# A change to a kernel

A Trainium2 kernel in raw Bass. Each change is traced through the code before it is run; then its result is given, and at the end why.

## The inputs

From the reference program:

~~~python
kernel_name = 'mk_cond_resid_d4_seqx_r8_c07b4d'
~~~

The reference program's inputs, by name, type and shape:

~~~text
x: float32 [32, 32, 256]
itok_B_1_198: int32 [32]
itok_B_0_6: int32 [32]
itok_Bx257_0_4111: int32 [32, 257]
itok_B_37_3939: int32 [32]
itok_B_0_15: int32 [32]
L0_cond_weights: float32 [200, 32, 32]
L1_cond_W: float32 [256, 256]
L1_cond_A: float32 [8, 16, 256]
L1_cond_Bm: float32 [8, 256, 16]
L1_cond_scalings: float32 [8]
L2_cond_Wq: float32 [256, 256]
L2_cond_Wk: float32 [128, 256]
L2_cond_Wv: float32 [128, 256]
L2_cond_Wo: float32 [256, 256]
L2_cond_q_norm_scale: float32 [32]
L2_cond_k_norm_scale: float32 [32]
L2_cond_k_blocks: float32 [4112, 4, 16, 32]
L2_cond_v_blocks: float32 [4112, 4, 16, 32]
L3_cond_W: float32 [16, 256, 256]
L3_cond_b: float32 [16, 256]
~~~

## The kernel

This version passes the check below. Parts that the changes do not touch are left out, as marked.

~~~python
from contextlib import ExitStack
import numpy as np
import concourse.bass as bass
from concourse import mybir
from concourse.alu_op_type import AluOpType as ALU
ACT = mybir.ActivationFunctionType
AX = mybir.AxisListType
F32 = mybir.dt.float32
BF16 = mybir.dt.bfloat16
I32 = mybir.dt.int32
P = 128
B, T, D = 32, 32, 256
KC = D // P
B4 = P // T
NT = B // B4
H, G, HD = 8, 4, 32
GS = H // G
KV = G * HD
BLOCK, WINDOW, NBLK = 16, 128, 257
SLOTS = 257
NPOOL = 16 * NBLK
SCALE = float(D) ** -0.5
EPS = 1e-6
THETA = 10000.0
ADAPTERS, RANK = 8, 16
EXPERTS = 16
NCOND = 200
KEYS = 160
KB = KEYS - P
WB = 11
WROWS = WB * BLOCK
SEQ_U = 11
UNITS = [(0, 11), (11, 11), (22, 10)]
NW = 3
NWI = B * NW
NEW0 = 0
WIN0 = NEW0 + B * T
NROWS = WIN0 + B * WROWS
BIG = 1e30
TURN, PV = 6, 7
KEEP_O, PROJECT, KEEP_X3, LAYER3, RESULT = (PV + i for i in (1, 1, 2, 2, 3))
TAIL = RESULT + 1
AHEAD = 10
TWO_PI_HI = 6.28125
TWO_PI_MID = 0.0019350051879882812
TWO_PI_LO = 2 * np.pi - TWO_PI_HI - TWO_PI_MID
ROUND = 12582912.0
PI_SAFE = 3.1415925
EARLY = ("unit_seq", "unit_blk", "unit_row", "wr_seq", "wr_blk", "wr_row", "in_tile", "quad", "inv")
LATE = ("ident",)
class Columns:
    def __init__(self):
        p = np.arange(P)
        r = lambda a: np.broadcast_to(np.asarray(a, np.float32), (P, len(a)))
        c = lambda a: np.asarray(a, np.float32).reshape(P, -1)
        half = HD // 2
        inv = (np.float32(1.0) / np.power(np.float32(THETA), np.arange(half, dtype=np.float32) / np.float32(half)))
        parts = {
            "ident": np.eye(P),
            "iota": r(np.arange(KEYS)),
            "inv": r(inv.astype(np.float32)),
            "quad": c([[q // T == j for j in range(B4)] for q in p]),
            "in_tile": c(p % T),
            "unit_seq": c([[q // WB == j for j in range(SEQ_U)] for q in p]),
            "unit_blk": c(p % WB),
            "unit_row": c([[min(u * SEQ_U + q // WB, B - 1) * SLOTS for u in range(3)] for q in p]),
            "wr_seq": c([[q // NW == j for j in range(B)] for q in p]),
            "wr_blk": c(p % NW),
            "wr_row": c(np.minimum(p // NW, B - 1) * SLOTS),
            "wr_off": c([[BLOCK * (q % NW) + o for o in range(BLOCK)] for q in p]),
            "wr_new": c(p // NW * T + NEW0 + 1),
            "later": c([[i < q for i in range(NWI)] for q in p]),
            "win_row": c([[WIN0 + q * WROWS + x + 1 for x in range(WROWS)] for q in p]),
            "adapter": c(p // RANK),
        }
        self.at, self.data, n = {}, [], 0
        parts = {**{k: parts[k] for k in EARLY}, **{k: v for k, v in parts.items() if k not in EARLY}}
        for k, v in parts.items():
            v = np.asarray(v, np.float32)
            if k == LATE[0]:
                self.early = n
            self.at[k] = (n, n + v.shape[1])
            self.data.append(v)
            n += v.shape[1]
        self.width = n
        self.data = np.ascontiguousarray(np.concatenate(self.data, 1), np.float32)
def program(nc, x, cond, adapter_idx, table, kv_lens, expert_ids, W0, W1, A1, B1, s1, Wq, Wk, Wv, Wo, q_norm, k_norm,
# ... lines 88 to 90 left out
    def sb(name, shape, dt=F32):
        return ctx.enter_context(nc.sbuf_tensor(name, shape, dt))
    def sem(name):
        return ctx.enter_context(nc.semaphore(name))
    with ctx:
        mix_rows = nc.dram_tensor("mix_rows", [B * T, T], F32).ap()
        kv_rows = nc.dram_tensor("kv_rows", [NROWS, 2 * KV], F32).ap()
        cst = sb("cst", [P, cols.width])
        def C(name, parts=P, a=0, b=None):
            lo, hi = cols.at[name]
            return cst[0:parts, lo + a:(hi if b is None else lo + b)]
# ... lines 102 to 104 left out
        natA = sb("natA", [P, D])
# ... lines 106 to 110 left out
        AT = sb("AT", [P, KC, P])
        BT = sb("BT", [P, D])
# ... lines 113 to 116 left out
        mix = sb("mix", [P, NT, P])
# ... lines 118 to 159 left out
        pos = sb("pos", [P, NT])
        ang = sb("ang", [P, NT, 2, HD // 2])
        turns = sb("turns", [P, NT, 2, HD // 2])
        trig = sb("trig", [P, NT, 2, HD // 2])
        ns = sb("ns", [P, 2, 2, HD])
        rot = sb("rot", [P, 2, 2, NT, HD])
        hi = sb("hi", [P, B])
        sel8 = sb("sel8", [P, NT, B4])
        mask = sb("mask", [P, B, KEYS], BF16)
        kvA_own = sb("kvA", [P, B // 2, 2 * KV])
        over_blkp = blkp[:, :, :].rearrange("p i c -> p (i c)").rearrange("p (b c) -> p b c", c=2 * KV)
        kvA = lambda b, c: kvA_own[:, b, c] if b < B // 2 else over_blkp[:, b - B // 2, c]
        kvB_own = sb("kvB", [P, NT // 2, 2 * KV])
        VBD = xin[:, 0:4, :].rearrange("p n c -> p (n c)").rearrange("p (g b c) -> p g b c", g=2, b=B4)
        kvB = lambda g, c: kvB_own[:, g, c] if g < NT // 2 else xin[:, g, c]
        KT = sb("KT", [P, 2, B4, KEYS])
        QBD = sb("QBD", [P, 2, B4, G, GS * T])
        S = sb("S", [P, 2, 2, KEYS])
        pr = sb("pr", [P, 2, 2, B4, KEYS])
        prB = sb("prB", [P, 2, 2, B4, KB])
        nb = sb("nb", [P, 4, 2])
        rs = sb("rs", [P, 8, 2])
        ri = sb("ri", [P, 8, 2])
        PTA = sb("PTA", [P, 3, 2, P])
        PTB = sb("PTB", [P, 2, 2, P])
        oT = sb("oT", [P, 2, B4, GS, T])
        x3T = sb("x3T", [P, 2, KC, P])
        NE = 8
        We_own = sb("We", [P, NE // 2, KC, D])
        over_kvn = kvn[:, :, :].rearrange("p n c -> p (n c)").rearrange("p (e c o) -> p e c o", e=NE // 2, c=KC)
        We = lambda b: (We_own if b % NE < NE // 2 else over_kvn)[:, b % (NE // 2), :, :]
        be = sb("be", [P, 2, D])
        res = nat[:, :, 0, :]
        over_kvA = kvA_own[:, :, :].rearrange("p b c -> p (b c)").rearrange("p (i c) -> p i c", i=2)
        blk_src = [blk[:, 0, :], blk[:, 1, :], blk[:, 2, :], over_kvA[:, 0, :], over_kvA[:, 1, :],
                   kvn[:, :, :].rearrange("p n c -> p (n c)")]
        blk_dst = [blkp[:, 0, :], blkp[:, 1, :], QBD[:, :, :, :, :].rearrange("p i b g c -> p (i b g c)"),
                   We_own[:, :, :, :].rearrange("p e c o -> p (e c o)"), blk[:, 2, :], over_kvA[:, 0, :]]
        bank = [ctx.enter_context(nc.psum_tensor(f"bank{i}", [P, 512], F32)) for i in range(8)]
        s_cst0 = sem("cst_early_loaded")
        s_cst, s_lens, s_cond, s_adp, s_ids, s_x = (sem(f"{n}_loaded") for n in ("cst", "lens", "cond", "adp", "ids", "x"))
        s_scal, s_norms, s_wo_l, s_wop = (sem(n) for n in ("scal_loaded", "norms_loaded", "wo_loaded", "wo_permuted"))
        s_w1, s_ab, s_kvw, s_qw = sem("w1_loaded"), sem("ab_loaded"), sem("kvw_loaded"), sem("qw_loaded")
        s_set = sem("constants_set")
        s_ix = sem("index_step")
        s_tidx, s_tab = sem("table_index_ready"), sem("table_read")
        s_mixg, s_mixs, s_mixw = sem("mix_gathered"), sem("mix_in_scratch"), sem("mix_loaded")
        s_kn, s_ksin, s_qn, s_qsin, s_pb = (sem(n) for n in ("k_scaled", "k_sines_ready", "q_scaled", "q_sines_ready", "tail_probs_ready"))
        s_bl = [sem(f"blocks_loaded{i}") for i in range(6)]
        s_perm = [sem(f"blocks_permuted{i}") for i in range(6)]
        s_winw = [sem(f"window_written{i}") for i in range(6)]
        s_neww = sem("new_rows_written")
        s_diag, s_brd, s_inr, s_cnt, s_val, s_nrow, s_rowf, s_rowT, s_rowi = (
            sem(n) for n in ("diagonals_ready", "blocks_broadcast", "writers_ready", "overwrites_counted", "valid_ready",
                             "new_row_found", "key_rows_ready", "key_rows_turned", "key_rows_int"))
        s_wt, s_wtA, s_wtD = sem("weights_turned"), sem("weights_kept_act"), sem("weights_kept_dve")
        s_mix = sem("mix_ready")
        s_l0, s_x1A, s_x1D = sem("mix_done"), sem("x1_kept_act"), sem("x1_kept_dve")
        s_xa, s_xas, s_l1, s_x2 = sem("down_done"), sem("down_kept"), sem("layer1_done"), sem("x2_kept")
        s_am = sem("adapter_mask_ready")
        s_kvp, s_kvk, s_qp, s_qk = sem("kv_projected"), sem("kv_kept"), sem("q_projected"), sem("q_kept")
        s_an, s_tr, s_rt = sem("angles_ready"), sem("trig_ready"), sem("rotation_ready")
        s_ss, s_rt2, s_nstep, s_kready, s_qready = (
            sem(n) for n in ("sums_ready", "roots_ready", "norm_step", "k_ready", "q_ready"))
        s_hi, s_dist, s_mask = sem("middles_ready"), sem("distances_ready"), sem("masks_ready")
        dist = lambda g: pr[:, g % 2, g // 2 % 2, :, :]
        s_kvA = [sem(f"kvA_loaded{i}") for i in range(B)]
        s_kvB = [sem(f"kvB_loaded{i}") for i in range(NT)]
        s_kt, s_kta, s_ktb, s_qt = sem("k_turned"), sem("kA_kept"), sem("kB_kept"), sem("q_kept_diagonal")
        s_qz, s_vbd = sem("q_diagonal_zeroed"), sem("v_diagonal_ready")
        s_sc, s_mx, s_exp, s_ri, s_pn = (sem(n) for n in (
            "scores_ready", "max_ready", "exp_ready", "inverse_ready", "probs_ready"))
        s_pt, s_pts, s_pv, s_ot = sem("probs_turned"), sem("probs_kept"), sem("pv_done"), sem("o_kept")
        s_wo, s_x3, s_l3, s_res = sem("wo_done"), sem("x3_kept"), sem("layer3_done"), sem("result_ready")
        s_we = [sem(f"expert_loaded{i}") for i in range(NE)]
        s_be = [sem(f"expert_bias_loaded{i}") for i in range(2)]
        s_out = [sem(f"output_written{i}") for i in range(2)]
        k_heads = lambda h: kvn[:, 4 * h:4 * h + 4, 0:KV].rearrange("p n (h e) -> p n h e", e=HD)
        q_heads = lambda h: qn[:, 4 * h:4 * h + 4, :].rearrange("p n (h e) -> p n h e", e=HD)
        of_half = lambda t, h: t[:, 4 * h:4 * h + 4, :].rearrange("p n (h e) -> p n h e", e=HD)
        k_sq, k_sin = (lambda h: of_half(ksq, h)), (lambda h: of_half(ksn, h))
        q_sq, q_cos, q_sin = (lambda h: of_half(qsq, h)), (lambda h: of_half(qcs, h)), (lambda h: of_half(qsn, h))
        table_of = lambda j, k, h, nh: rot[:, j, k, 4 * h:4 * h + 4, :].unsqueeze(2).broadcast_to([P, 4, nh, HD])
        turned = lambda m: m // B4 * (B4 + 1) + m % B4 + 2
        block = ctx.enter_context(nc.Block())
        pool_k = k_blocks.rearrange("n g o d -> n (g o d)")
        pool_v = v_blocks.rearrange("n g o d -> n (g o d)")
        LOADS = [(u, kv) for u in range(3) for kv in range(2)]
        def permutation(i):
            n = UNITS[LOADS[i][0]][1] * WB
            return (blk_src[i][0:n, :].rearrange("p (g o d) -> p g o d", g=G, o=BLOCK),
                    blk_dst[i][0:n, :].rearrange("p (o g d) -> p g o d", o=BLOCK, g=G))
        out_rows = out.rearrange("b t d -> (b t) d").rearrange("(n p) d -> n p d", p=P)
        @block.sync
        def _(sp):
            sp.dma_start(cond_i[:, :], cond.unsqueeze(1)).then_inc(s_cond, 16)
            sp.dma_start(lens_i[:, 0:B], kv_lens.partition_broadcast(P)).then_inc(s_lens, 16)
            sp.dma_start(cst[:, 0:cols.early], consts[:, 0:cols.early]).then_inc(s_cst0, 16)
# ... lines 258 to 310 left out
        def _(pool):
# ... lines 312 to 324 left out
            for oc in range(KC):
                pool.tensor_copy(wo_s[:, oc, :].rearrange("p (s g d) -> p g s d", s=GS, g=G),
                                 nat[:, oc, 3, :].rearrange("p (g s d) -> p g s d", g=G, s=GS)).then_inc(s_wop, 1)
            pool.wait_ge(s_tab, 64)
            def load_blocks(i):
                u, kv = LOADS[i]
                n = UNITS[u][1] * WB
                pool.indirect_dma_start(out=blk_src[i][0:n, :], out_offset=None, in_=(pool_k, pool_v)[kv],
                                        in_offset=bass.IndirectOffsetOnAxis(ap=tab_i[0:n, u:u + 1], axis=0)).then_inc(s_bl[i], 16)
# ... lines 334 to 337 left out
            for i in (0, 1):
                src, dst = permutation(i)
                pool.wait_ge(s_bl[i], 16)
                pool.tensor_copy(dst, src).then_inc(s_perm[i], 1)
            pool.wait_ge(s_winw[2], 16)
            pool.memset(QBD[:, :, :, :, :], 0.0).then_inc(s_qz, 1)
            for h in range(2):
                pool.wait_ge(s_kn, h + 1)
                pool.tensor_tensor(k_sin(h), k_heads(h), table_of(1, 1, h, G), ALU.mult).then_inc(s_ksin, 1)
            def gather_b(g):
                pool.indirect_dma_start(out=kvB(g, slice(0, 2 * KV)), out_offset=None, in_=kv_rows,
                                        in_offset=bass.IndirectOffsetOnAxis(ap=rowB[:, g:g + 1], axis=0)) \
                    .then_inc(s_kvB[g], 16)
            def gather_a(b):
                if b % B4 == 0:
                    gather_b(b // B4)
                pool.indirect_dma_start(out=kvA(b, slice(0, 2 * KV)), out_offset=None, in_=kv_rows,
                                        in_offset=bass.IndirectOffsetOnAxis(ap=rowA[:, b:b + 1], axis=0)).then_inc(s_kvA[b], 16)
            pool.wait_ge(s_l0, 4)
            pool.wait_ge(s_rowi, 5)
            for i in range(6):
                pool.wait_ge(s_winw[i], 16)
            pool.wait_ge(s_neww, 32)
            for b in range(AHEAD):
                gather_a(b)
            pool.wait_ge(s_cst0, 16)
            for n in range(B + 2):
                if n % B4 == 3 and n // B4 < NT:
                    g = n // B4
                    pool.wait_ge(s_kvB[g], 16)
                    if g >= 2:
                        pool.wait_ge(s_pv, B4 * (g - 1))
                    pool.tensor_tensor(VBD[:, g % 2, :, :],
                                       kvB(g, slice(KV, 2 * KV)).unsqueeze(1).broadcast_to([P, B4, KV]),
                                       C("quad").unsqueeze(2).broadcast_to([P, B4, KV]), ALU.mult).then_inc(s_vbd, 1)
                if n >= 2:
                    k = n - 2
                    pool.wait_ge(s_ri, k + 1)
                    pool.tensor_tensor(prB[:, k // B4 % 2, :, k % B4, :], pr[:, k // B4 % 2, :, k % B4, P:KEYS],
                                       ri[:, k % 8, :].unsqueeze(2).broadcast_to([P, 2, KB]), ALU.mult).then_inc(s_pb, 1)
                if n + AHEAD < B:
                    gather_a(n + AHEAD)
        @block.scalar
        def _(act):
            act.dma_start(cst[:, cols.early:], consts[:, cols.early:]).then_inc(s_cst, 16)
            act.dma_start(natA[:, :], A1.rearrange("n r d -> (n r) d")).then_inc(s_ab, 16)
            for oc in range(KC):
                act.dma_start(natB[:, oc, :].rearrange("p (n r) -> p n r", r=RANK),
                              B1[:, oc * P:(oc + 1) * P, :].rearrange("n o r -> o n r")).then_inc(s_ab, 16)
            act.dma_start(adp_i[:, :], adapter_idx.partition_broadcast(P)).then_inc(s_adp, 16)
            act.dma_start(scal[:, :], s1.unsqueeze(1).broadcast_to([ADAPTERS, RANK])).then_inc(s_scal, 16)
            for j, w in enumerate((q_norm, k_norm)):
                act.dma_start(ns[:, j, 0, :], w.partition_broadcast(P)).then_inc(s_norms, 16)
            act.dma_start(ids_i[:, :], expert_ids.unsqueeze(0)).then_inc(s_ids, 16)
            act.dma_start(nat[:, :, 3, :], Wo.rearrange("(c p) d -> p c d", p=P)).then_inc(s_wo_l, 16)
            def keep_weights(nth, src, dst):
                act.wait_ge(s_wt, nth)
                act.copy(dst[:, :, :], bank[src][:, :].rearrange("p (c o) -> p c o", c=2)).then_inc(s_wtA, 1)
            keep_weights(1, 0, W1T)
            for h in range(2):
# ... lines 398 to 400 left out
            for i in (2, 3):
                src, dst = permutation(i)
                act.wait_ge(s_bl[i], 16)
                act.copy(dst, src).then_inc(s_perm[i], 1)
            keep_weights(4, 2, WkvT)
            def distances(g):
                if g == 0:
                    act.wait_ge(s_hi, 1)
                if g >= 4:
                    act.wait_ge(s_mask, g - 3)
                for j in range(B4):
                    act.activation(dist(g)[:, j, :], C("iota"), ACT.Square, bias=hi[:, B4 * g + j:B4 * g + j + 1]) \
                        .then_inc(s_dist, 1)
# ... lines 414 to 417 left out
            act.wait_ge(s_cst0, 16)
            act.wait_ge(s_cst, 16)
            distances(0)
            distances(1)
            act.wait_ge(s_perm[5], 1)
            for t in range(NT // 2):
# ... lines 424 to 427 left out
                if t % 2:
                    h = t // 2
                    act.wait_ge(s_ss, h + 1)
                    act.activation(rstdk[:, 4 * h:4 * h + 4, :], ssk[:, 4 * h:4 * h + 4, :], ACT.Sqrt,
                                   bias=eps[:, 0:1], scale=1.0 / HD).then_inc(s_rt2, 1)
                    distances(2 + h)
            act.wait_ge(s_perm[0], 1)
            act.wait_ge(s_perm[1], 1)
            act.wait_ge(s_winw[4], 16)
            for t in range(NT // 2):
# ... lines 438 to 441 left out
                if t % 2:
# ... lines 443 to 447 left out
                    act.activation(rstd[:, 4 * h:4 * h + 4, :], ssq[:, 4 * h:4 * h + 4, :], ACT.Sqrt,
                                   bias=eps[:, 0:1], scale=1.0 / HD).then_inc(s_rt2, 1)
                    if h == 0:
                        distances(4)
                        distances(5)
            act.activation(warm[:, 1:2], eps[:, 0:1], ACT.Exp)
            def keep_q(g):
                act.wait_ge(s_kt, 2 * g + 2)
                if g >= 2:
                    act.wait_ge(s_sc, B4 * (g - 1))
                act.copy(KT[:, g % 2, :, P:KEYS], bank[2][:, 0:P].rearrange("p (b r) -> p b r", b=B4)).then_inc(s_ktb, 1)
                if g == 0:
                    act.wait_ge(s_qz, 1)
                for k in range(G):
                    q = slice(HD * k, HD * k + HD)
                    act.copy(QBD[q, g % 2, :, k, :].rearrange("p b (s t) -> p s b t", s=GS),
                             bank[2][q, P:P + 2 * P].rearrange("p (s b t) -> p s b t", s=GS, b=B4)).then_inc(s_qt, 1)
            def keep_probs(seq):
                g, j = divmod(seq, B4 + 1)
                act.wait_ge(s_pt, seq + 1)
                if j == 0:
                    if g >= 2:
                        act.wait_ge(s_pv, B4 * (g - 1))
                    dst = PTB[:, g % 2, :, :]
                else:
                    m = B4 * g + j - 1
                    if m >= 3:
                        act.wait_ge(s_pv, m - 2)
                    dst = PTA[:, m % 3, :, :]
                act.copy(dst, bank[5 + seq % 2][:, 0:2 * P].rearrange("p (u r) -> p u r", u=2)).then_inc(s_pts, 1)
            keep_q(0)
            for n in range(B + TURN):
                if n < B:
                    act.wait_ge(s_mx, 2 * n + 2)
                    if n >= 2 * B4:
                        m = n - 2 * B4
                        act.wait_ge(s_pt, turned(m))
                        act.wait_ge(s_pb, m + 1)
                    for u in range(2):
                        act.activation(pr[:, n // B4 % 2, u, n % B4, :], S[:, n % 2, u, :], ACT.Exp,
                                       bias=nb[:, n % 4, u:u + 1], scale=-1.0,
                                       accum_out=rs[:, n % 8, u:u + 1]).then_inc(s_exp, 1)
                if n % B4 == 1 and n // B4 + 1 < NT:
                    keep_q(n // B4 + 1)
                m = n - TURN
                if m >= 0:
                    if m % B4 == 0:
                        keep_probs(turned(m) - 2)
                    keep_probs(turned(m) - 1)
        @block.vector
        def _(dve):
            ix = [0]
            def step(ins):
                ix[0] += 1
                ins.then_inc(s_ix, 1)
                dve.wait_ge(s_ix, ix[0])
            tt, ts, stt, cp = dve.tensor_tensor, dve.tensor_scalar, dve.scalar_tensor_tensor, dve.tensor_copy
            dve.wait_ge(s_lens, 16)
            dve.wait_ge(s_set, 3)
# ... lines 507 to 525 left out
            step(tt(hi[:, :], lens[:, 0:B], first[:, 0:B], ALU.subtract))
            ts(hi[:, :], hi[:, :], -1.0, (WINDOW - 1) / 2, ALU.mult, ALU.add).then_inc(s_ix, 1)
            ix[0] += 1
            dve.wait_ge(s_ix, ix[0])
# ... lines 530 to 534 left out
            for k in range(2):
                tt(ang[:, :, k, :], pos[:, :].unsqueeze(2).broadcast_to([P, NT, HD // 2]),
                   C("inv").unsqueeze(1).broadcast_to([P, NT, HD // 2]), ALU.mult).then_inc(s_ix, 1)
            ix[0] += 2
            dve.wait_ge(s_ix, ix[0])
# ... lines 540 to 549 left out
            def masks(g):
                dve.wait_ge(s_dist, B4 * (g + 1))
                ts(mask[:, B4 * g:B4 * g + B4, :], dist(g), (WINDOW / 2) ** 2, -BIG, ALU.is_ge, ALU.mult).then_inc(s_mask, 1)
            dve.wait_ge(s_wt, 2)
            cp(AT[:, :, :], bank[1][:, 0:D].rearrange("p (c o) -> p c o", c=KC)).then_inc(s_wtD, 1)
            cp(BT[:, :], bank[1][:, D:2 * D]).then_inc(s_wtD, 1)
            for h in range(2):
                n4 = slice(4 * h, 4 * h + 4)
                dve.wait_ge(s_mixw, 16)
                dve.wait_ge(s_cst, 16)
                for t in range(4 * h, 4 * h + 4):
                    tt(mix[:, t, :].rearrange("p (q d) -> p q d", q=B4),
                       mixw[:, t, :].unsqueeze(1).broadcast_to([P, B4, T]),
                       C("quad").unsqueeze(2).broadcast_to([P, B4, T]), ALU.mult).then_inc(s_ix, 1)
                ix[0] += 4
                dve.wait_ge(s_ix, ix[0])
                tt(mix[:, n4, :], mix[:, n4, :], ident.unsqueeze(1).broadcast_to([P, 4, P]), ALU.add).then_inc(s_mix, 1)
            dve.wait_ge(s_adp, 16)
            dve.wait_ge(s_scal, 16)
            step(cp(amask[:, :], adp_i[:, :]))
            ts(amask[:, :], amask[:, :], C("adapter"), scal[:, 0:1], ALU.is_equal, ALU.mult).then_inc(s_am, 1)
            def scale_down(h):
                dve.wait_ge(s_xa, h + 1)
                tt(xaT[:, 512 * h:512 * h + 512].rearrange("p (b t) -> p b t", t=T),
                   bank[2 + h][:, :].rearrange("p (b t) -> p b t", t=T),
                   amask[:, 16 * h:16 * h + 16].unsqueeze(2).broadcast_to([P, 16, T]), ALU.mult).then_inc(s_xas, 1)
            def residual(k):
                oc, h = k % 2, k // 2
                dve.wait_ge(s_l1, k + 1)
                if k == 0:
                    dve.wait_ge(s_x1A, 2)
                    dve.wait_ge(s_x1D, 2)
                tt(x2T[:, oc, 512 * h:512 * h + 512], bank[(4, 5, 6, 0)[k]][:, :],
                   x1T[:, oc, 512 * h:512 * h + 512], ALU.add).then_inc(s_x2, 1)
            def permute(i, source_of):
                src, dst = permutation(i)
                dve.wait_ge(s_bl[i], 16)
                dve.wait_ge(s_perm[source_of], 1)
                cp(dst, src).then_inc(s_perm[i], 1)
            dve.wait_ge(s_tab, 64)
            for u in range(4):
                n = UNITS[u][1] * WB if u < 3 else NWI
                cp(tab[0:n, u:u + 1], tab_i[0:n, u:u + 1]).then_inc(s_ix, 1)
            ix[0] += 4
            dve.wait_ge(s_ix, ix[0])
            for u in range(4):
                n = UNITS[u][1] * WB if u < 3 else NWI
                ts(diag[0:n, u, 0:n], C("ident", n, 0, n), tab[0:n, u:u + 1], None, ALU.mult).then_inc(s_diag, 1)
            for h in range(2):
                dve.wait_ge(s_l0, 2 * h + 2)
                cp(x1T[:, 1, 512 * h:512 * h + 512], bank[(6, 1)[h]][:, :]).then_inc(s_x1D, 1)
            step(tt(sel[0:NWI, 0, 0:B], slot[0:NWI, 3, 0:B], C("wr_seq", NWI), ALU.mult))
            step(dve.tensor_reduce(pick[0:NWI, 4:5], sel[0:NWI, 0, 0:B], AX.X, ALU.add))
# ... lines 603 to 607 left out
            stt(later[0:NWI, :], bank[7][0:NWI, B * WB:B * WB + NWI], tab[0:NWI, 3:4], C("later", NWI),
                ALU.is_equal, ALU.mult).then_inc(s_inr, 1)
            ts(hit[0:NWI, :], bank[7][0:NWI, 0:B * WB], tab[0:NWI, 3:4], None, ALU.is_equal).then_inc(s_inr, 1)
            dve.wait_ge(s_am, 1)
            scale_down(0)
            dve.wait_ge(s_cnt, 1)
            step(stt(wr[0:NWI, 1, :], bank[7][0:NWI, 448:448 + BLOCK], 0.0, wr[0:NWI, 2, :], ALU.is_equal, ALU.mult))
            tt(wr[0:NWI, 3, :], wr[0:NWI, 1, :], wr[0:NWI, 0, :], ALU.mult).then_inc(s_val, 1)
            scale_down(1)
            step(tt(sel[0:B, 1, 0:B], slot[0:B, 1, 0:B], C("ident", B, 0, B), ALU.mult))
# ... lines 618 to 625 left out
            for k in (1, 2, 3):
                ts(bits[0:B, k:k + 1], bits[0:B, k:k + 1], 1.0 / (1 << k), None, ALU.mult).then_inc(s_ix, 1)
            ix[0] += 3
            dve.wait_ge(s_ix, ix[0])
# ... lines 630 to 633 left out
            for kc in range(KC):
                cp(WqT[:, kc, :, :].rearrange("p s (g d) -> p s g d", g=G),
                   bank[3][:, kc * D:(kc + 1) * D].rearrange("p (g s d) -> p s g d", g=G, s=GS)).then_inc(s_wtD, 1)
            dve.wait_ge(s_nrow, 1)
            step(stt(rows[:, 0, :], bank[7][0:B, 0:WROWS], 0.0, C("win_row", B), ALU.is_equal, ALU.mult))
# ... lines 639 to 654 left out
            for j in range(2):
                for k in range(2):
                    for hf in range(2):
                        e = slice(HD // 2 * hf, HD // 2 * hf + HD // 2)
                        tt(rot[:, j, k, :, e], trig[:, :, 1 - k, :],
                           ns[:, j, k, e].unsqueeze(1).broadcast_to([P, NT, HD // 2]), ALU.mult).then_inc(s_rt, 1)
            dve.wait_ge(s_rt, 8)
            nstep = [0]
            def nlink(ins):
                nstep[0] += 1
                ins.then_inc(s_nstep, 1)
                dve.wait_ge(s_nstep, nstep[0])
            def norm_rotate(j, h, nh, heads, sq, cosp, sinp, ss, rr, kept, scaled, sin_done, done):
                def sums():
                    dve.wait_ge(s_kvk if j else s_qk, kept)
                    dve.tensor_reduce(ss[:, 4 * h:4 * h + 4, :], sq, AX.X, ALU.add).then_inc(s_ss, 1)
                def scale():
                    dve.wait_ge(s_rt2, h + 1 if j else h + 3)
                    nlink(dve.reciprocal(rr[:, 4 * h:4 * h + 4, :], rr[:, 4 * h:4 * h + 4, :]))
                    tt(heads, heads, rr[:, 4 * h:4 * h + 4, :].unsqueeze(3).broadcast_to([P, 4, nh, HD]), ALU.mult).then_inc(scaled, 1)
                def cosines():
                    dve.wait_ge(scaled, h + 1)
                    nlink(tt(cosp, heads, table_of(j, 0, h, nh), ALU.mult))
                def sines():
                    if j == 0:
                        tt(sinp, heads, table_of(0, 1, h, nh), ALU.mult).then_inc(sin_done, 1)
                def add_halves():
                    e0, e1 = slice(0, HD // 2), slice(HD // 2, HD)
                    dve.wait_ge(sin_done, h + 1)
                    tt(heads[:, :, :, e0], cosp[:, :, :, e0], sinp[:, :, :, e1], ALU.add).then_inc(s_nstep, 1)
                    tt(heads[:, :, :, e1], cosp[:, :, :, e1], sinp[:, :, :, e0], ALU.add).then_inc(s_nstep, 1)
                    nstep[0] += 2
                    dve.wait_ge(s_nstep, nstep[0])
                    dve.sem_inc(done, 1)
# ... lines 689 to 693 left out
            SUMS, BY_ROOT, COS, SIN, ADD = range(5)
# ... lines 695 to 718 left out
            for g in range(NT // 2, NT):
                masks(g)
            def keep_k(g):
                dve.wait_ge(s_kt, 2 * g + 1)
                if g >= 2:
                    dve.wait_ge(s_sc, B4 * (g - 1))
                cp(KT[:, g % 2, :, 0:P], bank[1][:, :].rearrange("p (b r) -> p b r", b=B4)).then_inc(s_kta, 1)
            q_part[1][BY_ROOT]()
            keep_k(0)
            q_part[1][COS]()
            q_part[1][SIN]()
            dve.wait_ge(s_mask, NT)
            def normalise(n):
                dve.wait_ge(s_exp, 2 * n + 2)
                dve.reciprocal(ri[:, n % 8, :], rs[:, n % 8, :]).then_inc(s_ri, 1)
                dve.wait_ge(s_ri, n + 1)
                for u in range(2):
                    e_ = pr[:, n // B4 % 2, u, n % B4, 0:P]
                    ts(e_, e_, ri[:, n % 8, u:u + 1], None, ALU.mult).then_inc(s_pn, 1)
            for n in range(B + TAIL):
                if n < B:
                    dve.wait_ge(s_sc, n + 1)
                    if n >= 2:
                        dve.wait_ge(s_exp, 2 * n - 2)
                    for u in range(2):
                        dve.tensor_tensor_reduce(S[:, n % 2, u, :], bank[3 + n % 2][:, u * KEYS:(u + 1) * KEYS], mask[:, n, :],
                                                 -SCALE, 3e38, ALU.add, ALU.min, nb[:, n % 4, u:u + 1]).then_inc(s_mx, 1)
                k = n - KEEP_O
                if 0 <= k < B and k % B4 == B4 - 1:
                    g = k // B4
                    dve.wait_ge(s_pv, k + 1)
                    if g >= 2:
                        dve.wait_ge(s_wo, g - 1)
                    cp(oT[:, g % 2, :, :, :].rearrange("p b s t -> p b (s t)"),
                       bank[0][:, 0:D].rearrange("p (b c) -> p b c", b=B4)).then_inc(s_ot, 1)
                if 2 <= n < B + 2:
                    normalise(n - 2)
                if n == 3:
                    q_part[1][ADD]()
                if n % B4 == 1 and n // B4 + 1 < NT:
                    keep_k(n // B4 + 1)
                k = n - KEEP_X3
                if 0 <= k < B and k % B4 == B4 - 1:
                    g = k // B4
                    dve.wait_ge(s_wo, g + 1)
                    if g >= 2:
                        dve.wait_ge(s_l3, g - 1)
                    tt(x3T[:, g % 2, :, :], bank[7][:, 0:D].rearrange("p (c r) -> p c r", c=KC),
                       x2T[:, :, g * P:(g + 1) * P], ALU.add).then_inc(s_x3, 1)
                k = n - RESULT
                if 0 <= k < B and k % B4 == B4 - 1:
                    g = k // B4
                    dve.wait_ge(s_l3, g + 1)
                    dve.wait_ge(s_be[g % 2], 16 * B4 * (g // 2 + 1))
                    if g >= 2:
                        dve.wait_ge(s_out[g % 2], 16 * (g // 2))
                    tt(res[:, g % 2, :], bank[7][:, D:2 * D], be[:, g % 2, :], ALU.add).then_inc(s_res, 1)
        @block.tensor
        def _(pe):
            mm, tr = pe.matmul, pe.transpose
            pe.wait_ge(s_cst, 16)
            def turn_square(j, src, m, waits):
                for s, v in waits:
                    pe.wait_ge(s, v)
                for kc in range(KC):
                    for oc in range(KC):
                        c0 = kc * D + oc * P
                        i_ = tr(bank[j][:, c0:c0 + P], src[:, oc, m, kc * P:(kc + 1) * P], ident)
                i_.then_inc(s_wt, 1)
# ... lines 788 to 794 left out
            for h in range(2):
                pe.wait_ge(s_mix, h + 1)
                pe.wait_ge(s_x, 16 * (h + 1)) if h == 0 else pe.wait_ge(s_x, 32)
                if h == 0:
                    pe.wait_ge(s_x, 32)
# ... lines 800 to 814 left out
            def down(h):
                pe.wait_ge(s_x1A, h + 1)
                pe.wait_ge(s_x1D, h + 1)
                for kc in range(KC):
                    i_ = mm(bank[2 + h][:, :], AT[:, kc, :], x1T[:, kc, 512 * h:512 * h + 512], start=(kc == 0), stop=(kc == KC - 1))
                i_.then_inc(s_xa, 1)
# ... lines 821 to 829 left out
            pe.wait_ge(s_inr, 2)
            mm(bank[7][0:NWI, 448:448 + BLOCK], later[0:NWI, :], wr[0:NWI, 2, :], start=True, stop=True).then_inc(s_cnt, 1)
            def layer1(k):
                oc, h = k % 2, k // 2
                o = bank[(4, 5, 6, 0)[k]]
                for kc in range(KC):
                    mm(o[:, :], W1T[:, kc, oc * P:(oc + 1) * P], x1T[:, kc, 512 * h:512 * h + 512], start=(kc == 0), stop=False)
                pe.wait_ge(s_xas, h + 1)
                mm(o[:, :], BT[:, oc * P:(oc + 1) * P], xaT[:, 512 * h:512 * h + 512], start=False, stop=True).then_inc(s_l1, 1)
            def project_kv(h):
                pe.wait_ge(s_x2, 2 * (h + 1))
                pe.wait_ge(s_xas, 2)
                for t in range(4 * h, 4 * h + 4):
                    for kc in range(KC):
                        i_ = mm(bank[1 + t // 2][:, (t % 2) * D:(t % 2) * D + D], x2T[:, kc, t * P:(t + 1) * P], WkvT[:, kc, :],
                                start=(kc == 0), stop=(kc == KC - 1))
                    if t % 2:
                        i_.then_inc(s_kvp, 1)
# ... lines 848 to 863 left out
            tr(bank[7][:, 200:200 + B], rows[:, 1, 0:P], ident[0:B, 0:B])
            tr(bank[7][0:KB, 240:240 + B], rows[:, 1, P:KEYS], ident[0:B, 0:B]).then_inc(s_rowT, 1)
            layer1(3)
            project_kv(1)
# ... lines 868 to 895 left out
            def scores(n):
                g, j = divmod(n, B4)
                if j == 0:
                    pe.wait_ge(s_kta, g + 1)
                    pe.wait_ge(s_ktb, g + 1)
                    pe.wait_ge(s_qt, G * (g + 1))
                if n >= 2:
                    pe.wait_ge(s_mx, 2 * (n - 1))
                for u in range(2):
                    i_ = mm(bank[3 + n % 2][:, u * KEYS:(u + 1) * KEYS],
                            QBD[:, g % 2, j, 2 * u:2 * u + 2, :].rearrange("p g c -> p (g c)"), KT[:, g % 2, j, :],
                            start=True, stop=True)
                i_.then_inc(s_sc, 1)
            def turn_probs(seq):
                g, j = divmod(seq, B4 + 1)
                if j == 0:
                    pe.wait_ge(s_pb, B4 * (g + 1))
                else:
                    pe.wait_ge(s_pn, 2 * (B4 * g + j))
                if seq >= 2:
                    pe.wait_ge(s_pts, seq - 1)
                else:
                    pe.wait_ge(s_qk, 4)
                for u in range(2):
                    src = prB[:, g % 2, u, :, :].rearrange("p b r -> p (b r)") if j == 0 else pr[:, g % 2, u, j - 1, 0:P]
                    i_ = tr(bank[5 + seq % 2][:, u * P:(u + 1) * P], src, ident)
                i_.then_inc(s_pt, 1)
            def pv(n):
                g, j = divmod(n, B4)
                pe.wait_ge(s_pts, g * (B4 + 1) + j + 2)
                if j == 0:
                    if g:
                        pe.wait_ge(s_ot, g)
                    else:
                        pe.wait_ge(s_qk, 6)
                pe.wait_ge(s_vbd, g + 1)
                for k in range(G):
                    o = bank[0][HD * k:HD * k + HD, j * GS * T:(j + 1) * GS * T]
                    c = slice(GS * T * (k % 2), GS * T * (k % 2) + GS * T)
                    v = slice(KV + HD * k, KV + HD * k + HD)
                    mm(o, kvA(n, v), PTA[:, n % 3, k // 2, c], start=True, stop=False)
                    i_ = mm(o, VBD[:, g % 2, j, HD * k:HD * k + HD], PTB[:, g % 2, k // 2, c], start=False, stop=True)
                i_.then_inc(s_pv, 1)
            def project(g):
                pe.wait_ge(s_ot, g + 1)
                if g:
                    pe.wait_ge(s_res, g)
                else:
                    pe.wait_ge(s_qk, 8)
                for oc in range(KC):
                    for s in range(GS):
                        i_ = mm(bank[7][:, oc * P:(oc + 1) * P], WoT[:, s, oc * P:(oc + 1) * P], oT[:, g % 2, :, s, :],
                                start=(s == 0), stop=(s == GS - 1))
                i_.then_inc(s_wo, 1)
            def layer3(g):
                pe.wait_ge(s_x3, g + 1)
                o = bank[7][:, D:2 * D]
                for kc in range(KC):
                    mm(o[:, kc * P:(kc + 1) * P], x3T[:, g % 2, kc, :], ident, start=(kc == 0), stop=False, skip_group_check=True)
                for j in range(B4):
                    b = B4 * g + j
                    pe.wait_ge(s_we[b % NE], 16 * (b // NE + 1))
                    for kc in range(KC):
                        i_ = mm(o[T * j:T * j + T, :], x3T[:, g % 2, kc, T * j:T * j + T], We(b)[:, kc, :],
                                start=False, stop=(kc == KC - 1), skip_group_check=True)
                i_.then_inc(s_l3, 1)
            turn_k(0)
            scores(0)
            for n in range(B + TAIL):
                if n + 1 < B:
                    scores(n + 1)
                if n % B4 == 1 and n // B4 + 1 < NT:
                    turn_k(n // B4 + 1)
                m = n - TURN
                if 0 <= m < B:
                    if m % B4 == 0:
                        turn_probs(turned(m) - 2)
                    turn_probs(turned(m) - 1)
                if 0 <= n - PV < B:
                    pv(n - PV)
                k = n - PROJECT
                if 0 <= k < B and k % B4 == B4 - 1:
                    project(k // B4)
                k = n - LAYER3
                if 0 <= k < B and k % B4 == B4 - 1:
                    layer3(k // B4)
_INS = ["x", "itok_B_1_198", "itok_B_0_6", "itok_Bx257_0_4111", "itok_B_37_3939", "itok_B_0_15", "L0_cond_weights",
        "L1_cond_W", "L1_cond_A", "L1_cond_Bm", "L1_cond_scalings", "L2_cond_Wq", "L2_cond_Wk", "L2_cond_Wv",
        "L2_cond_Wo", "L2_cond_q_norm_scale", "L2_cond_k_norm_scale", "L2_cond_k_blocks", "L2_cond_v_blocks",
        "L3_cond_W", "L3_cond_b"]
def kernel(**inputs):
    from concourse import bacc
    from concourse.bass_utils import run_bass_kernel_spmd
    nc = bacc.Bacc("TRN2", target_bir_lowering=False, num_devices=1)
    arrays, args = {}, []
    for name in _INS:
        a = np.ascontiguousarray(inputs[name])
        arrays[f"in_{name}"] = a
        args.append(nc.dram_tensor(f"in_{name}", a.shape, mybir.dt.from_np(a.dtype), kind="ExternalInput").ap())
    c = Columns().data
    arrays["in_consts"] = c
    args.append(nc.dram_tensor("in_consts", c.shape, F32, kind="ExternalInput").ap())
    args.append(nc.dram_tensor("out", (B, T, D), F32, kind="ExternalOutput").ap())
# ... lines 999 to 1002 left out
~~~

## The check

Each version is built for the chip and then run in the instruction-level simulator with its race detector on. The run must end, and the outputs must be finite and agree with the reference within bounds. A version can fail by a data race, a semaphore race, a deadlock, NaN or inf, wrong values, a read of memory that it has not written, or a refusal by the build. The simulator fills memory that was never written with NaN and refuses most reads of bytes that still belong to an earlier tile.

## Change 1, to the kernel above

~~~diff
--- before.py
+++ after.py
@@ -48,6 +48,7 @@
 PI_SAFE = 3.1415925
 EARLY = ("unit_seq", "unit_blk", "unit_row", "wr_seq", "wr_blk", "wr_row", "in_tile", "quad", "inv")
 LATE = ("ident",)
+HD2 = G // 2 * HD
 class Columns:
     def __init__(self):
         p = np.arange(P)
@@ -72,6 +73,8 @@
             "later": c([[i < q for i in range(NWI)] for q in p]),
             "win_row": c([[WIN0 + q * WROWS + x + 1 for x in range(WROWS)] for q in p]),
             "adapter": c(p // RANK),
+            "fold": c([[q % (GS * T) == i for i in range(GS * T)] for q in p]),
+            "spread": c([[q // (GS * T) == i // HD for i in range(HD2)] for q in p]),
         }
         self.at, self.data, n = {}, [], 0
         parts = {**{k: parts[k] for k in EARLY}, **{k: v for k, v in parts.items() if k not in EARLY}}
@@ -176,7 +179,8 @@
         QBD = sb("QBD", [P, 2, B4, G, GS * T])
         S = sb("S", [P, 2, 2, KEYS])
         pr = sb("pr", [P, 2, 2, B4, KEYS])
-        prB = sb("prB", [P, 2, 2, B4, KB])
+        rib = sb("rib", [P, 2, B4, GS * T])
+        over_o = natA[:, :].rearrange("p (b c) -> p b c", b=B4)
         nb = sb("nb", [P, 4, 2])
         rs = sb("rs", [P, 8, 2])
         ri = sb("ri", [P, 8, 2])
@@ -204,7 +208,7 @@
         s_ix = sem("index_step")
         s_tidx, s_tab = sem("table_index_ready"), sem("table_read")
         s_mixg, s_mixs, s_mixw = sem("mix_gathered"), sem("mix_in_scratch"), sem("mix_loaded")
-        s_kn, s_ksin, s_qn, s_qsin, s_pb = (sem(n) for n in ("k_scaled", "k_sines_ready", "q_scaled", "q_sines_ready", "tail_probs_ready"))
+        s_kn, s_ksin, s_qn, s_qsin = (sem(n) for n in ("k_scaled", "k_sines_ready", "q_scaled", "q_sines_ready"))
         s_bl = [sem(f"blocks_loaded{i}") for i in range(6)]
         s_perm = [sem(f"blocks_permuted{i}") for i in range(6)]
         s_winw = [sem(f"window_written{i}") for i in range(6)]
@@ -227,8 +231,9 @@
         s_kvB = [sem(f"kvB_loaded{i}") for i in range(NT)]
         s_kt, s_kta, s_ktb, s_qt = sem("k_turned"), sem("kA_kept"), sem("kB_kept"), sem("q_kept_diagonal")
         s_qz, s_vbd = sem("q_diagonal_zeroed"), sem("v_diagonal_ready")
-        s_sc, s_mx, s_exp, s_ri, s_pn = (sem(n) for n in (
-            "scores_ready", "max_ready", "exp_ready", "inverse_ready", "probs_ready"))
+        s_sc, s_mx, s_exp, s_ri, s_rd, s_rb, s_rk = (sem(n) for n in (
+            "scores_ready", "max_ready", "exp_ready", "inverse_ready", "inverse_diagonal_ready", "inverse_spread",
+            "inverse_kept"))
         s_pt, s_pts, s_pv, s_ot = sem("probs_turned"), sem("probs_kept"), sem("pv_done"), sem("o_kept")
         s_wo, s_x3, s_l3, s_res = sem("wo_done"), sem("x3_kept"), sem("layer3_done"), sem("result_ready")
         s_we = [sem(f"expert_loaded{i}") for i in range(NE)]
@@ -361,6 +366,7 @@
             for b in range(AHEAD):
                 gather_a(b)
             pool.wait_ge(s_cst0, 16)
+            pool.wait_ge(s_cst, 16)
             for n in range(B + 2):
                 if n % B4 == 3 and n // B4 < NT:
                     g = n // B4
@@ -370,11 +376,15 @@
                     pool.tensor_tensor(VBD[:, g % 2, :, :],
                                        kvB(g, slice(KV, 2 * KV)).unsqueeze(1).broadcast_to([P, B4, KV]),
                                        C("quad").unsqueeze(2).broadcast_to([P, B4, KV]), ALU.mult).then_inc(s_vbd, 1)
-                if n >= 2:
-                    k = n - 2
-                    pool.wait_ge(s_ri, k + 1)
-                    pool.tensor_tensor(prB[:, k // B4 % 2, :, k % B4, :], pr[:, k // B4 % 2, :, k % B4, P:KEYS],
-                                       ri[:, k % 8, :].unsqueeze(2).broadcast_to([P, 2, KB]), ALU.mult).then_inc(s_pb, 1)
+                if n >= B4 and n % B4 == 1:
+                    g = n // B4 - 1
+                    pool.wait_ge(s_ri, g + 1)
+                    if g >= 1:
+                        pool.wait_ge(s_rb, g)
+                    for u in range(2):
+                        pool.tensor_tensor(rib[:, u, :, :], C("fold").unsqueeze(1).broadcast_to([P, B4, GS * T]),
+                                           ri[:, B4 * (g % 2):B4 * (g % 2) + B4, u].unsqueeze(2).broadcast_to([P, B4, GS * T]),
+                                           ALU.mult).then_inc(s_rd, 1)
                 if n + AHEAD < B:
                     gather_a(n + AHEAD)
         @block.scalar
@@ -482,7 +492,7 @@
                     if n >= 2 * B4:
                         m = n - 2 * B4
                         act.wait_ge(s_pt, turned(m))
-                        act.wait_ge(s_pb, m + 1)
+                        act.wait_ge(s_ri, m // B4 + 1)
                     for u in range(2):
                         act.activation(pr[:, n // B4 % 2, u, n % B4, :], S[:, n % 2, u, :], ACT.Exp,
                                        bias=nb[:, n % 4, u:u + 1], scale=-1.0,
@@ -728,13 +738,11 @@
             q_part[1][COS]()
             q_part[1][SIN]()
             dve.wait_ge(s_mask, NT)
-            def normalise(n):
-                dve.wait_ge(s_exp, 2 * n + 2)
-                dve.reciprocal(ri[:, n % 8, :], rs[:, n % 8, :]).then_inc(s_ri, 1)
-                dve.wait_ge(s_ri, n + 1)
-                for u in range(2):
-                    e_ = pr[:, n // B4 % 2, u, n % B4, 0:P]
-                    ts(e_, e_, ri[:, n % 8, u:u + 1], None, ALU.mult).then_inc(s_pn, 1)
+            def invert(g):
+                dve.wait_ge(s_exp, 2 * B4 * (g + 1))
+                if g >= 2:
+                    dve.wait_ge(s_rd, 2 * (g - 1))
+                dve.reciprocal(ri[:, B4 * (g % 2):B4 * (g % 2) + B4, :], rs[:, B4 * (g % 2):B4 * (g % 2) + B4, :]).then_inc(s_ri, 1)
             for n in range(B + TAIL):
                 if n < B:
                     dve.wait_ge(s_sc, n + 1)
@@ -746,13 +754,16 @@
                 k = n - KEEP_O
                 if 0 <= k < B and k % B4 == B4 - 1:
                     g = k // B4
+                    dve.wait_ge(s_rb, g + 1)
+                    cp(over_o, bank[0][:, D:2 * D].rearrange("p (b c) -> p b c", b=B4)).then_inc(s_rk, 1)
+                    dve.wait_ge(s_rk, g + 1)
                     dve.wait_ge(s_pv, k + 1)
                     if g >= 2:
                         dve.wait_ge(s_wo, g - 1)
-                    cp(oT[:, g % 2, :, :, :].rearrange("p b s t -> p b (s t)"),
-                       bank[0][:, 0:D].rearrange("p (b c) -> p b c", b=B4)).then_inc(s_ot, 1)
-                if 2 <= n < B + 2:
-                    normalise(n - 2)
+                    tt(oT[:, g % 2, :, :, :].rearrange("p b s t -> p b (s t)"),
+                       bank[0][:, 0:D].rearrange("p (b c) -> p b c", b=B4), over_o, ALU.mult).then_inc(s_ot, 1)
+                if n >= B4 and n % B4 == 0 and n // B4 <= NT:
+                    invert(n // B4 - 1)
                 if n == 3:
                     q_part[1][ADD]()
                 if n % B4 == 1 and n // B4 + 1 < NT:
@@ -908,16 +919,13 @@
                 i_.then_inc(s_sc, 1)
             def turn_probs(seq):
                 g, j = divmod(seq, B4 + 1)
-                if j == 0:
-                    pe.wait_ge(s_pb, B4 * (g + 1))
-                else:
-                    pe.wait_ge(s_pn, 2 * (B4 * g + j))
+                pe.wait_ge(s_exp, 2 * B4 * (g + 1) if j == 0 else 2 * (B4 * g + j))
                 if seq >= 2:
                     pe.wait_ge(s_pts, seq - 1)
                 else:
                     pe.wait_ge(s_qk, 4)
                 for u in range(2):
-                    src = prB[:, g % 2, u, :, :].rearrange("p b r -> p (b r)") if j == 0 else pr[:, g % 2, u, j - 1, 0:P]
+                    src = pr[:, g % 2, u, :, P:KEYS] if j == 0 else pr[:, g % 2, u, j - 1, 0:P]
                     i_ = tr(bank[5 + seq % 2][:, u * P:(u + 1) * P], src, ident)
                 i_.then_inc(s_pt, 1)
             def pv(n):
@@ -936,6 +944,12 @@
                     mm(o, kvA(n, v), PTA[:, n % 3, k // 2, c], start=True, stop=False)
                     i_ = mm(o, VBD[:, g % 2, j, HD * k:HD * k + HD], PTB[:, g % 2, k // 2, c], start=False, stop=True)
                 i_.then_inc(s_pv, 1)
+            def spread(g):
+                pe.wait_ge(s_rd, 2 * (g + 1))
+                for u in range(2):
+                    i_ = mm(bank[0][HD2 * u:HD2 * u + HD2, D:2 * D], C("spread"), rib[:, u, :, :].rearrange("p b c -> p (b c)"),
+                            start=True, stop=True)
+                i_.then_inc(s_rb, 1)
             def project(g):
                 pe.wait_ge(s_ot, g + 1)
                 if g:
@@ -973,6 +987,8 @@
                     turn_probs(turned(m) - 1)
                 if 0 <= n - PV < B:
                     pv(n - PV)
+                    if (n - PV) % B4 == B4 - 1:
+                        spread((n - PV) // B4)
                 k = n - PROJECT
                 if 0 <= k < B and k % B4 == B4 - 1:
                     project(k // B4)
~~~

### Trace

1. The diff, hunk by hunk.
 - `HD2 = G // 2 * HD` is 64.
 - Constants `fold` and `spread` are added, 64 columns each.
 - `prB` goes; `rib` [P,2,4,64] comes; `over_o` is a view of `natA`.
 - `s_pb` and `s_pn` go; `s_rd`, `s_rb`, `s_rk` come.
 - Pool waits `s_cst`. Its tail-probability multiply becomes a product `fold * ri` into `rib`, once per group.
 - ScalarE's reuse wait on `pr` and `rs` moves from `s_pb` to `s_ri`.
 - VectorE's `normalise(n)` becomes `invert(g)`. The `oT` copy becomes a copy of bank 0 columns 256:512 to `over_o`, then a multiply.
 - `turn_probs` waits `s_exp` and reads the tail from `pr`.
 - `spread(g)` writes bank 0 columns 256:512 after each group's last `pv`.

2. Is the arithmetic the same? `spread(g)` gives out[i,(b,c)] = sum over q of [q//64 == i//32] * [q%64 == c] * ri[q,b,u]. Only q = 64*(i//32)+c survives. In `scores`, rows of unit u come from `QBD[..., 2*u:2*u+2, :]`, so row q is head group 2u + q//64 at column q%64. The output partition is 64u+i, so its group is 2u + i//32. That is the k of `bank[0][HD*k:...]`, whose column block j*64+c matches (b,c). The divisor reaches the right element, and the division commutes with the sum over keys, since both matmuls of `pv` use the same row's inverse.

3. Slots. `rs[:, n % 8]` for n = 4g+j is slot 4(g%2)+j, the range `invert(g)` reads. For g=7 that is slots 4..7, from n=28..31. `s_ri` now counts groups, 1 to 8. ScalarE at n=8 has m=0 and waits `s_ri` 1; at n=31, m=23, it waits 6, which is `invert(5)`, the last reader of slots 4..7. So `rs` is not overwritten early.

4. `pr` reuse. The tail reader is now PE at seq 5g, beside the main transposes at 5g+j+1. ScalarE waits `s_pt >= turned(m)`: for m=0 that is 2, so seq 0 (all four tails) and seq 1 are done; for m=5 it is 8, covering seq 5, 6 and 7. PE matmuls complete in program order, as the Trainium skill's TensorE page says, so the count covers both readers. No in-place VectorE write of `pr` remains, and no other reader is printed.

5. Does `turn_probs` read after the write? For j=0, `2 * B4 * (g + 1)` is 8 for g=0: all four sequences' two Exps. For j=1..4, 2(4g+j) covers sequence 4g+j-1. The increments sit on the activations themselves. The tail source `pr[:, g % 2, u, :, P:KEYS]` is [128,4,32], stepping 160 elements between blocks. It keeps dim 0 as partitions and has 128 free elements in order (b r), the order `prB` had. The old source was flattened to two dims; whether the transpose builder takes three free-form dims is not settled by a printed line. `project` already passes a three-dim operand, `oT[:, g % 2, :, s, :]`, on the moving side. The SBUF page describes a general start plus step/count operand, so the hardware form allows this one. A residual builder risk stays.

6. `ri` and `rib`. Pool runs g=0 at n=5 and g=7 at n=33, the last trip of `range(B + 2)`. It waits `s_ri` g+1, then writes both halves, `s_rd` reaching 2(g+1). `spread(g)` waits exactly that. Overwriting `rib` for g≥1 waits `s_rb` g, meaning `spread(g-1)` is complete; only its second matmul increments, and order on PE covers the first. `invert(g)` for g≥2 waits `s_rd` 2(g-1), so both products of group g-2 have read the slots. `fold` is written by the late constant load, and `pool.wait_ge(s_cst, 16)` precedes its use.

7. Bank 0. Could `spread` meet VectorE there? `spread(0)` follows `pv(3)`; `pv(0)` waited `s_qk` 6, and for g≥1 `pv(4g)` waits `s_ot` g, so VectorE has finished both its reads of the previous group. VectorE reads columns 256:512 after `s_rb` g+1, when PE has nothing queued for bank 0 before `pv(4g+4)`, itself held on `s_ot` g+1. `project` writes bank 7. The start flag of `spread` clears written bits over whole quadrants, as the PSUM page warns, but the four `pv` groups have closed by then, and data is not cleared. The next `pv` starts afresh. Output partitions 0:64 and 64:128 begin at legal positions; 256 fp32 columns fit the bank.

8. `over_o`. The copy is followed by `dve.wait_ge(s_rk, g + 1)`, and a semaphore is one of the cures that the VectorE page gives for a same-engine read after a write. The next group's copy over it follows `s_rb` g+2, behind `pv(4g+4)` and `s_ot` g+1, so the multiply has finished. The multiply takes one PSUM and one SBUF input, which is legal. `natA` holds A1 early; `dve.wait_ge(s_wt, 2)` precedes the AT and BT copies, which points to its turns being complete. Any later alias lies in lines left out.

9. Deadlock, middle trip g=2. VectorE at n=12 runs `invert(2)`: it needs `s_exp` 24 (ScalarE n=11, whose maxima are already issued) and `s_rd` 2 from Pool n=5. Pool at n=13 waits `s_rb` 2, `spread(1)` at PE n=14. By then Pool has issued gathers through 22; PE needs `turn_k(4)` at n=13, keys 16..19, so they suffice. VBD for group 1 was made at Pool n=7. VectorE at n=19 waits `s_rb` 3, from PE n=18, which needs Pool's `s_rd` 6 and nothing later from VectorE. `scores(19)` is also issued at PE n=18, and `scores(20)` needs only the n=18 maxima. ScalarE at n=8 waits `s_ri` 1, set at VectorE n=4.

10. The tail: `invert(7)` at n=32 needs `s_exp` 64; Pool n=33; `spread(7)` at PE n=38; VectorE n=39. All lie inside B+TAIL = 43. Space: `rib` and `prB` are both 2048 bytes per partition, constants add 512; the total cannot be formed.

11. Forecast: every new buffer has a closing wait, and the schedule advances. The riskiest access is `spread` into bank 0 beside VectorE's reads, closed by `pe.wait_ge(s_ot, g)` in `pv`. The three-dim transpose source is the remaining doubt. A pass is expected.

Verdict before the run: it passes the check (chance of passing: 80 in 100).

### Result

The version was refused by the build.

~~~text
AssertionError: matmul: the stationary operand (lhsT) lowers to [[2560, 128], [160, 4], [1, 32]], which must be a [K, M] pattern with exactly one free dimension (got 3 dims including the partition dim); slice or rearrange lhsT so its free dims merge (the compiler back end: "RHS AP can only have one free dimension")
  line 1015, in kernel: program(nc, *args)
  line 787, in program: @block.tensor
  line 986, in _: turn_probs(turned(m) - 2)
  line 929, in turn_probs: i_ = tr(bank[5 + seq % 2][:, u * P:(u + 1) * P], src, ident)
~~~

## Trying a fix

Step 5 left this doubt open. `tr` makes `src` the stationary operand; for j == 0 it lowers to `[160, 4], [1, 32]`, two free dimensions where one is required. `project` passes its three dims as moving operand, a different rule. Four 32-column transposes into partitions 32*b supply the same tail layout.

~~~diff
--- before.py
+++ after.py
@@ -926,6 +926,9 @@
                     pe.wait_ge(s_qk, 4)
                 for u in range(2):
-                    src = pr[:, g % 2, u, :, P:KEYS] if j == 0 else pr[:, g % 2, u, j - 1, 0:P]
-                    i_ = tr(bank[5 + seq % 2][:, u * P:(u + 1) * P], src, ident)
+                    if j == 0:
+                        for b in range(B4):
+                            i_ = tr(bank[5 + seq % 2][KB * b:KB * b + KB, u * P:(u + 1) * P], pr[:, g % 2, u, b, P:KEYS], ident)
+                    else:
+                        i_ = tr(bank[5 + seq % 2][:, u * P:(u + 1) * P], pr[:, g % 2, u, j - 1, 0:P], ident)
                 i_.then_inc(s_pt, 1)
             def pv(n):
~~~

Each tail source is now [128, 32] with one unit-step free dimension, and its output starts at partition 0, 32, 64 or 96, so row 32*b+r holds key r of sequence b as `PTB` expects. `s_pt` still rises once, on the last of eight transposes, which complete in program order. No space or count changes. The remaining risks are a transpose rule for offset outputs, and a `natA` alias or other fault that the refusal hid. Chance of passing: 82 in 100.

The patched version was refused by the build.

~~~text
DOES NOT COMPILE: (Matmult: I-2167)Source Kernel "kernel:"File "kernel.py",line 930 [INTERNAL_ERROR] [NCC_IBIR151] PSUM partition on transpose matrix multiplication outputs must be 0, got partition 32 instead!
[cut]
~~~

### A second try, on top of the first

The stationary-pattern fault is gone, but the patch fell short: its replacement breaks another rule. NCC_IBIR151 requires a transpose-mode output to start at PSUM partition 0 and got 32. That is b == 1 in `bank[5 + seq % 2][KB * b:KB * b + KB, ...]`; b == 2 and b == 3 would give 64 and 96. One transpose from partition 0 would need the four tails contiguous, which the 160-element rows of `pr` do not give. A plain matmul against `ident` yields out[r, c] = sum over q of pr[q, r] * ident[q, c] = pr[c, r], the same turn. Plain matmuls may start at those partitions: `pv` writes from `HD * k` and `layer3` from `T * j`. The main-key transposes and the printed `tr` calls into bank 7 already start at partition 0.

~~~diff
--- before.py
+++ after.py
@@ -928,5 +928,6 @@
                     if j == 0:
                         for b in range(B4):
-                            i_ = tr(bank[5 + seq % 2][KB * b:KB * b + KB, u * P:(u + 1) * P], pr[:, g % 2, u, b, P:KEYS], ident)
+                            i_ = mm(bank[5 + seq % 2][KB * b:KB * b + KB, u * P:(u + 1) * P], pr[:, g % 2, u, b, P:KEYS], ident,
+                                    start=True, stop=True)
                     else:
                         i_ = tr(bank[5 + seq % 2][:, u * P:(u + 1) * P], pr[:, g % 2, u, j - 1, 0:P], ident)
~~~

The tail turn no longer uses transpose mode, and its operand shapes match forms that `pv` and `layer3` already use. Each output is one closed group; the second unit's start clears bits in the quadrant, not the first unit's data. `s_pt` keeps its count and comes on the last matmul. An fp32 identity product may round, which the bounds should absorb. A fault in the simulator that both refusals hid, such as an alias of `natA`, is the main risk. Chance of passing: 85 in 100.

The patched version passed the check.

The run confirms that the build takes the tail turned by plain matmuls against `ident` and that the outputs stay within the bounds; the patched version was not run on a chip. The patch cures the fault for the check. It keeps the whole change, with `prB` and Pool's multiply into it gone, and gives up transpose mode for the tails: eight matmuls per group replace two transposes. No other printed place needs mending.

## Why change 1 failed

One rule refused change 1, by the build's message: a stationary operand has exactly one free dimension. A second, that a transpose-mode output starts at PSUM partition 0, refused only the first try. Before the change, `prB` protected these lines: its last axes `B4, KB` lie without gaps, so `rearrange("p b r -> p (b r)")` gave one run, and one full-height transpose covered all four tails. The first call with `j == 0` broke the first rule while the program was built.

On a chip. The build refuses this version, so no program exists and nothing reaches a chip.

The trace in hindsight. Step 5 reached the right operand and gave its shape, then leaned on two comparisons that do not carry over. `oT[:, g % 2, :, s, :]` in `project` is, as the step itself says, on the moving side. The SBUF page's step/count form says how an engine operand is encoded; it does not say what the build accepts as a stationary operand.

The printed code held hints. The removed line flattened its source with `"p b r -> p (b r)"`, and `scores` flattens its stationary `QBD` slice with `"p g c -> p (g c)"`. Asking whether the new slice could be flattened the same way gives a block step of 160 against the 32 needed, so no.

Step 11 kept the point only as "the remaining doubt" and named `spread` as the riskiest access. The numbers that decide the other hazards, in steps 3, 6 and 10, hold on a recount.

Two statements are too broad, though neither bears on the refusal. Step 4 says that no other reader of `pr` is printed, but `masks` reads it through `dist`; `dve.wait_ge(s_mask, NT)` closes those reads before the first maxima, and so before the first Exp. Step 9 says that `scores(20)` needs only the n=18 maxima, but 20 opens group 5, so it also waits `s_kta` 6, `s_ktb` 6 and `s_qt` 24, which `keep_k(5)` and `keep_q(5)` set at n=17.

The first try put transposes at offset partitions, for which no printed line is a precedent: the offset outputs in `pv` and `layer3` belong to plain matmuls. Its forecast did name that risk, and the patched version removes it.

To carry over. When a change drops a staging copy and feeds a strided slice straight to a transpose or as a matmul's stationary operand, check that its free dims merge into one; a multi-dim moving operand is no precedent. If the slice is split into several transposes, check each output's start partition too: a plain matmul at an offset is no precedent for a transpose.
